# A change to a kernel

A Trainium2 kernel in Tile for eight cores. Each change is traced through the code before it is run; then its result is given, and at the end why.

## The inputs

From the reference program:

~~~python
kernel_name = 'mk_adj_ffn_d1_adj_r2_20ecc3'
~~~

The reference program's inputs, by name, type and shape, before any split over the cores:

~~~text
x: bfloat16 [128, 128, 128]
adj: bfloat16 [128, 128, 128]
L0_gnn_e_weight: bfloat16 [128, 128]
L0_gnn_Wx: bfloat16 [128, 128]
L0_gnn_Wh: bfloat16 [128, 128]
L0_gnn_b: bfloat16 [128]
L0_ffn_gate_w: bfloat16 [128, 16]
L0_ffn_gate_b: bfloat16 [16]
L0_ffn_w1: bfloat16 [16, 128, 256]
L0_ffn_b1: bfloat16 [16, 256]
L0_ffn_w2: bfloat16 [16, 256, 128]
L0_ffn_b2: bfloat16 [16, 128]
L0_ffn_gamma: bfloat16 [128]
L0_ffn_beta: bfloat16 [128]
~~~

## The kernel

This version passes the check below.

~~~python
import contextlib
from concourse import mybir, masks
import concourse.bass as bass
BF = mybir.dt.bfloat16
F32 = mybir.dt.float32
ALU = mybir.AluOpType
ACTF = mybir.ActivationFunctionType
ENG = mybir.EngineType
NB = 16
L = 128
D = 128
NE = 16
S = 8
NCH = L // S
SP_ = 32
NA = 10
NXP = 5
NSEM = 16
def input_shard_spec():
    cores = ("core_a", "core_b", "hbm")
    return {"x": (cores, None, None), "adj": (cores, None, None)}
def kernel(tc, ins, outs):
    nc = tc.nc
    x, adj = ins["x"], ins["adj"]
    out = outs[0]
    st = contextlib.ExitStack()
    with st:
        st.enter_context(tc.manual_schedule())
        cst = st.enter_context(tc.tile_pool(name="cst", bufs=1))
        wk = st.enter_context(tc.tile_pool(name="wk", bufs=3))
        big = st.enter_context(tc.tile_pool(name="big", bufs=3))
        hp = st.enter_context(tc.tile_pool(name="hp", bufs=5))
        dr = st.enter_context(tc.tile_pool(name="dr", bufs=3, space=bass.MemoryType.DRAM))
        ppx = st.enter_context(tc.tile_pool(name="ppx", bufs=2, space=bass.MemoryType.PSUM))
        ppz = st.enter_context(tc.tile_pool(name="ppz", bufs=3, space=bass.MemoryType.PSUM))
        ppo = st.enter_context(tc.tile_pool(name="ppo", bufs=2, space=bass.MemoryType.PSUM))
        ppt = st.enter_context(tc.tile_pool(name="ppt", bufs=1, space=bass.MemoryType.PSUM))
        x_l = cst.tile([128, NB, D], BF, name="x_l")
        g_l = cst.tile([128, NB, L], BF, name="g_l")
        ew = cst.tile([128, 128], BF, name="ew")
        wx = cst.tile([128, 128], BF, name="wx")
        wh = cst.tile([128, 128], BF, name="wh")
        bvec = cst.tile([128, 1], BF, name="bvec")
        gw = cst.tile([128, NE], BF, name="gw")
        b2 = cst.tile([128, D], BF, name="b2")
        gam = cst.tile([128, D], BF, name="gam")
        bet = cst.tile([128, D], BF, name="bet")
        gbt = cst.tile([128, NE], BF, name="gbt")
        w1 = cst.tile([128, NE, 256], BF, name="w1")
        w1a = cst.tile([128, NE, 256], BF, name="w1a")
        x_t = cst.tile([128, NCH, D], BF, name="x_t")
        w2 = cst.tile([128, NE, 2, D], BF, name="w2")
        def ld_x(c):
            def f():
                nc.sync.dma_start(out=x_t[:, c, :], in_=x[:, c * S:(c + 1) * S, :].rearrange("b t d -> b (t d)"))
            return f
        for q in range(4):
            bs = slice(q * 4, q * 4 + 4)
            nc.sync.dma_start(out=x_l[:, bs, :], in_=x[bs].rearrange("b l d -> l b d"))
            nc.sync.dma_start(out=g_l[:, bs, :], in_=adj[bs].rearrange("b l d -> l b d"))
        nc.scalar.dma_start(out=ew[:], in_=ins["L0_gnn_e_weight"][:, :])
        nc.scalar.dma_start(out=wx[:], in_=ins["L0_gnn_Wx"][:, :])
        warm = cst.tile([128, 1], F32, name="warm")
        nc.vector.memset(warm[:], 0.0)
        nc.scalar.activation(warm[:], warm[:], ACTF.Tanh)
        nc.sync.dma_start(out=bvec[:], in_=ins["L0_gnn_b"][:].rearrange("(p o) -> p o", o=1))
        nc.sync.dma_start(out=wh[:], in_=ins["L0_gnn_Wh"][:, :])
        nc.sync.dma_start(out=gw[:], in_=ins["L0_ffn_gate_w"][:, :])
        for c in range(8):
            ld_x(c)()
        nc.sync.dma_start(out=w1[:], in_=ins["L0_ffn_w1"].rearrange("e h f -> h e f"))
        nc.sync.dma_start(out=w1a[127:128, :, :], in_=ins["L0_ffn_b1"].rearrange("(o e) f -> o e f", o=1))
        nc.sync.dma_start(out=gbt[:], in_=ins["L0_ffn_gate_b"][:].partition_broadcast(128))
        nc.sync.dma_start(out=bet[:], in_=ins["L0_ffn_beta"][:].partition_broadcast(128))
        for c in range(8, NCH):
            ld_x(c)()
        nc.sync.dma_start(out=w2[:], in_=ins["L0_ffn_w2"].rearrange("e (a p) h -> p e a h", p=128))
        nc.vector.memset(b2[:], 0.0)
        nc.sync.dma_start(out=b2[0:NE, :], in_=ins["L0_ffn_b2"][:, :])
        nc.sync.dma_start(out=gam[:], in_=ins["L0_ffn_gamma"][:].partition_broadcast(128))
        idf = cst.tile([128, 128], F32, name="idf")
        masks.make_identity(nc, idf[:])
        half = cst.tile([128, 4], F32, name="half")
        nc.gpsimd.memset(half[:], 0.5)
        nhalf = cst.tile([128, 1], F32, name="nhalf")
        nc.gpsimd.memset(nhalf[:], -0.5)
        h0 = cst.tile([128, NB], BF, name="h0")
        nc.vector.memset(h0[:], 0.0)
        ones = cst.tile([128, 512], BF, name="ones")
        nc.vector.memset(ones[:], 1.0)
        Gp = [cst.tile([128, 128], BF, name=f"Gp{i}") for i in range(2)]
        xa = [cst.tile([128, 128], BF, name=f"xa{i}") for i in range(2)]
        for i in range(2):
            nc.vector.memset(Gp[i][:], 0.0)
            nc.vector.memset(xa[i][:], 1.0)
        cmat = cst.tile([128, 128], BF, name="cmat")
        nc.vector.tensor_scalar(cmat[:], idf[:], 1.0 / 128, None, ALU.subtract)
        idb = cst.tile([128, 128], BF, name="idb")
        nc.vector.tensor_copy(idb[:], idf[:])
        amat = cst.tile([128, 128], BF, name="amat")
        nc.gpsimd.affine_select(out=amat[:], in_=idb[:], compare_op=ALU.is_ge, fill=-1.0, base=126,
                                pattern=[[0, 128]], channel_multiplier=-1)
        rmat = cst.tile([128, 128], BF, name="rmat")
        nc.vector.tensor_copy(rmat[:], idb[:])
        nc.vector.memset(rmat[:, 127:128], -1.0)
        nc.gpsimd.affine_select(out=rmat[:], in_=rmat[:], compare_op=ALU.is_ge, fill=0.0, base=126,
                                pattern=[[0, 128]], channel_multiplier=-1)
        bdiag = cst.tile([128, 128], BF, name="bdiag")
        igh = cst.tile([128, 128 + NE], BF, name="igh")
        nc.vector.tensor_copy(igh[:, 0:128], idf[:])
        gl = cst.tile([128, NE], BF, name="gl")
        W = cst.tile([128, 128], BF, name="W")
        xT = cst.tile([128, NCH, 128], BF, name="xT")
        P_sb = cst.tile([128, L, NB], BF, name="P_sb")
        def rsq(o, v):
            nc.gpsimd.tensor_scalar(o, v, 1e-5, None, ALU.add)
            nc.gpsimd.tensor_tensor(o, o, nhalf[:], ALU.pow)
        pst = {}
        def fuse_w():
            p_e = ppt.tile([128, 128], F32, name="pt", tag="pt")
            nc.tensor.matmul(p_e[:], lhsT=ew[:], rhs=cmat[:], start=True, stop=True)
            ewT = cst.tile([128, 128], BF, name="ewT")
            nc.scalar.copy(ewT[:], p_e[:])
            p_w = ppt.tile([128, 128], F32, name="pt", tag="pt")
            nc.tensor.matmul(p_w[:], lhsT=ewT[:], rhs=wx[:], start=True, stop=True)
            nc.scalar.copy(W[:], p_w[:])
        def prep_stats(q):
            mv = wk.tile([128, 4, 2], F32, name="mv", bufs=4)
            sums = wk.tile([128, 4], F32, name="sums", bufs=4)
            rs = wk.tile([128, 4], F32, name="rs", bufs=4)
            pst[q] = mv, sums, rs
            stt = wk.tile([128, 4, 6], F32, name="stt", bufs=4)
            for j in range(4):
                nc.vector.bn_stats(stt[:, j, :], x_l[:, q * 4 + j, :])
            for j in range(4):
                nc.vector.bn_aggr(mv[:, j, :], stt[:, j, :])
            nc.gpsimd.tensor_scalar(rs[:], mv[:, :, 1], 1e-5, None, ALU.add)
            nc.gpsimd.tensor_tensor(rs[:], rs[:], half[:], ALU.pow)
            for j in range(4):
                junk = wk.tile([128, L], BF, name="junk")
                nc.scalar.activation(junk[:], g_l[:, q * 4 + j, :], ACTF.Copy, accum_out=sums[:, j:j + 1])
        def prep_agg(q):
            bs = slice(q * 4, q * 4 + 4)
            mv, sums, rs = pst[q]
            ri = wk.tile([128, 4], F32, name="ri", bufs=4)
            nc.vector.scalar_tensor_tensor(ri[:], sums[:], 1e-7, rs[:], ALU.max, ALU.mult)
            rr = wk.tile([128, 4], F32, name="rr", bufs=4)
            nc.vector.reciprocal(rr[:], ri[:])
            pz = ppz.tile([128, 4, 128], F32, name="pz", tag="pz")
            xs = wk.tile([128, 4, D], BF, name="xs", bufs=4)
            nc.vector.tensor_tensor(xs[:], x_l[:, bs, :], rr[:].unsqueeze(2).to_broadcast([128, 4, D]), ALU.mult)
            for j in range(4):
                nc.tensor.matmul(pz[:, j, :], lhsT=xs[:, j, :], rhs=g_l[:, q * 4 + j, :], start=True, stop=True)
            if q < 3:
                nc.scalar.copy(P_sb[:, :, bs], pz[:].rearrange("p b m -> p m b"))
            else:
                nc.scalar.copy(P_sb[:, 0:SP_, bs], pz[:, :, 0:SP_].rearrange("p b m -> p m b"))
                nc.vector.tensor_copy(P_sb[:, SP_:, bs], pz[:, :, SP_:].rearrange("p b m -> p m b"))
        yT = {}
        psx = {}
        def scan_bias(k):
            def f():
                p = ppx.tile([128, SP_, NB], F32, name="px", tag="px")
                psx[k] = p
                nc.tensor.matmul(p[:], lhsT=bdiag[:], rhs=ones[:], start=True, stop=False, skip_group_check=True)
            return f
        def scan_pre(k, lo=0, hi=SP_):
            def f():
                nc.tensor.matmul(psx[k][:, lo:hi, :], lhsT=W[:], rhs=P_sb[:, k * SP_ + lo:k * SP_ + hi, :],
                                 start=False, stop=False, skip_group_check=True)
            return f
        prep_stats(0)
        prep_stats(1)
        fuse_w()
        prep_agg(0)
        prep_stats(2)
        prep_agg(1)
        prep_stats(3)
        nc.vector.tensor_scalar(bdiag[:], idf[:], bvec[:, 0:1], None, ALU.mult)
        scan_bias(0)()
        prep_agg(2)
        prep_agg(3)
        units = []
        def add(key, fn):
            units.append((key, len(units), fn))
        def aug_gate():
            p = ppt.tile([128, NE], F32, name="pt", tag="pt")
            nc.tensor.matmul(p[:], lhsT=cmat[:], rhs=gw[:], start=True, stop=True)
            nc.vector.tensor_copy(igh[:, 128:], p[:])
            nc.vector.tensor_tensor(gl[:], p[:], igh[:, 128:], ALU.subtract)
        def aug_w1(e):
            def f():
                p = ppz.tile([128, 256], F32, name="pz", tag="pz")
                nc.tensor.matmul(p[:], lhsT=amat[:], rhs=w1[:, e, :], start=True, stop=True)
                nc.vector.tensor_copy(w1a[0:127, e, :], p[0:127, :])
            return f
        def tr_x(i):
            def f():
                p = ppz.tile([128, 4, 128], BF, name="pz", tag="pz")
                for j in range(4):
                    nc.tensor.transpose(p[:, j, :], x_t[:, 4 * i + j, :], idb[:])
                nc.vector.tensor_copy(xT[:, 4 * i:4 * i + 4, :], p[:])
            return f
        def scan_step(t):
            def f():
                c, tl = divmod(t, S)
                if tl == 0:
                    yT[c] = big.tile([128, NB, S], BF, name="yT", bufs=5)
                if t == 0:
                    hprev = h0[:]
                else:
                    pc, ptl = divmod(t - 1, S)
                    hprev = yT[pc][:, :, ptl]
                ps = psx[t // SP_][:, t % SP_, :]
                nc.tensor.matmul(ps, lhsT=wh[:], rhs=hprev, start=False, stop=True, skip_group_check=True)
            return f
        def scan_act(t):
            def f():
                c, tl = divmod(t, S)
                nc.scalar.activation(yT[c][:, :, tl], psx[t // SP_][:, t % SP_, :], ACTF.Tanh)
            return f
        TF = 5.0
        G8 = TF / 8
        ev = [dr.tile([8, 128, D], BF, name=f"ev{c}", bufs=1) for c in range(NCH)]
        osb = [cst.tile([128, D], BF, name=f"osb{c}") for c in range(NCH)]
        env = {c: {} for c in range(NCH)}
        cc = st.enter_context(tc.collective(replica_groups=[list(range(8))],
                                            shared_outs=[e[:] for e in ev], sems=NSEM))
        def stage_a(c, ab):
            e_ = env[c]
            def a0():
                p = ppt.tile([128, 128 + NE], F32, name="pt", tag="pt")
                yf = yT[c][:].rearrange("p b t -> p (b t)")
                pg = p[:, 128:]
                nc.tensor.matmul(p[:], lhsT=yf, rhs=igh[:], start=True, stop=False, skip_group_check=True)
                nc.tensor.matmul(pg, lhsT=yf, rhs=gl[:], start=False, stop=False, skip_group_check=True)
                nc.tensor.matmul(pg, lhsT=xT[:, c, :], rhs=igh[:, 128:], start=False, stop=False, skip_group_check=True)
                nc.tensor.matmul(pg, lhsT=xT[:, c, :], rhs=gl[:], start=False, stop=True, skip_group_check=True)
                e_["p"] = p
            def a1():
                x1 = e_["x1"] = wk.tile([128, D], F32, name="x1", bufs=3)
                nc.vector.tensor_tensor(x1[:], e_["p"][:, 0:128], x_t[:, c, :], ALU.add)
            def a1b():
                pg = e_["pg"] = wk.tile([128, NE], F32, name="pg")
                nc.scalar.copy(pg[:], e_["p"][:, 128:])
            def a2():
                stt = e_["st"] = wk.tile([128, 6], F32, name="st1")
                nc.vector.bn_stats(stt[:], e_["x1"][:])
            def a3():
                mv = e_["mv"] = wk.tile([128, 2], F32, name="mv1")
                nc.vector.bn_aggr(mv[:], e_["st"][:])
            def a4():
                r = e_["r"] = wk.tile([128, 1], F32, name="r1")
                rsq(r[:], e_["mv"][:, 1:2])
            def a4b():
                e_["x1b"] = wk.tile([128, D], F32, name="x1b", bufs=6)
                nc.gpsimd.tensor_tensor(e_["x1b"][:], e_["x1"][:], bet[:], ALU.add)
            def a5():
                lg = e_["lg"] = wk.tile([128, NE], F32, name="lg")
                nc.vector.scalar_tensor_tensor(lg[:], e_["pg"][:], e_["r"][:, 0:1], gbt[:], ALU.mult, ALU.add)
            def a6():
                mx = e_["mx"] = wk.tile([128, 8], F32, name="mx")
                nc.vector.max(mx[:], e_["lg"][:])
            def a7():
                nc.vector.tensor_scalar(xa[c % 2][:, 0:127], e_["x1"][:, 0:127], e_["mv"][:, 0:1], e_["r"][:, 0:1],
                                        ALU.subtract, ALU.mult)
            def a8():
                ctr = e_["ctr"] = wk.tile([128, 1], F32, name="ctr")
                mx = e_["mx"]
                nc.vector.tensor_scalar(ctr[:], mx[:, 0:1], mx[:, 1:2], -0.5, ALU.add, ALU.mult)
            def a9():
                msk = e_["msk"] = wk.tile([128, NE], F32, name="msk")
                nc.vector.tensor_scalar(msk[:], e_["lg"][:], e_["mx"][:, 1:2], 0.5, ALU.is_ge, ALU.mult)
            def a10():
                th = e_["th"] = wk.tile([128, NE], F32, name="th")
                nc.scalar.activation(th[:], e_["lg"][:], ACTF.Tanh, bias=e_["ctr"][:, 0:1])
            def a11():
                nc.vector.scalar_tensor_tensor(Gp[c % 2][:, 0:NE], e_["th"][:], 1.0, e_["msk"][:], ALU.add, ALU.mult)
            def a12():
                p2 = ppt.tile([128, 128], BF, name="pt", tag="pt")
                nc.tensor.transpose(p2[:], xa[c % 2][:], idb[:])
                e_["p2"] = p2
            def a13():
                e_["xaT"] = big.tile([128, 128], BF, name="xaT", bufs=5)
                nc.scalar.copy(e_["xaT"][:], e_["p2"][:])
            def a14():
                p = ppt.tile([128, 128], BF, name="pt", tag="pt")
                nc.tensor.transpose(p[:], Gp[c % 2][:], idb[:])
                e_["p3"] = p
            def a15():
                e_["GT"] = big.tile([128, 128], BF, name="GT", bufs=5)
                nc.vector.tensor_copy(e_["GT"][:], e_["p3"][:])
            def a16():
                wbc = e_["wbc"] = big.tile([128, NE, 128], BF, name="wbc", bufs=3)
                scr = dr.tile([NE, 128], BF, name="scr")
                nc.sync.dma_start(out=scr[:], in_=e_["GT"][0:NE, :])
                nc.sync.dma_start(out=wbc[:].rearrange("p e t -> p (e t)"),
                                  in_=scr[:].rearrange("e t -> (e t)").partition_broadcast(128))
            fast = ((0.05, a0), (0.4, a1), (0.38, a1b), (0.65, a2), (0.95, a3), (1.15, a4), (1.9, a4b), (2.1, a5),
                    (2.35, a6), (2.4, a7), (2.7, a8), (2.75, a9), (2.95, a10), (2.9, a12), (3.2, a13), (3.4, a11),
                    (3.6, a14), (3.8, a15), (4.1, a16))
            slots = ((3.3, a0), (4.0, a1), (3.7, a1b), (4.65, a2), (5.0, a3), (5.2, a4), (7.8, a4b), (7.15, a5),
                     (7.5, a6), (7.65, a7), (8.1, a8), (8.3, a9), (9.04, a10), (8.4, a12), (9.4, a13), (10.0, a11),
                     (10.4, a14), (10.9, a15), (11.3, a16))
            for (d, f), (ds, _) in zip(fast, slots):
                add(ab + d if c < 3 else slot(8 * (c - 3) + ds), f)
        def XS(c, i):
            def f():
                if i == 0:
                    env[c]["xs"] = big.tile([128, NA, 128], BF, name="xse", bufs=3)
                en, a, b = ((nc.gpsimd, 0, 2), (nc.gpsimd, 2, NXP), (nc.vector, NXP, NA))[i]
                en.tensor_tensor(env[c]["xs"][:, a:b, :], env[c]["wbc"][:, a:b, :],
                                 env[c]["xaT"][:].unsqueeze(1).to_broadcast([128, b - a, 128]), ALU.mult)
            return f
        ga = []
        for i in range(0, NA, 2):
            ga.append(("A", [(i, 0), (i, 1), (i + 1, 0), (i + 1, 1)]))
        d0 = NA
        gd = [("D", [(d0 + k, 0) for k in range(4)]), ("D", [(d0 + k, 1) for k in range(4)]),
              ("D", [(d0 + 4, 0), (d0 + 5, 0), (d0 + 4, 1), (d0 + 5, 1)])]
        groups = [gd[0], ga[0], gd[1], ga[1], ga[2], gd[2], ga[3], ga[4]]
        def Z(c, g, k):
            def f():
                kind, blk = groups[g]
                e_ = env[c]
                if k == 0:
                    e_["pz", g] = ppz.tile([128, 4, 128], F32, name="pz", tag="pz")
                    e_["h", g] = hp.tile([128, 4, 128], BF, name="h")
                pz, h = e_["pz", g], e_["h", g]
                lo, hi = 2 * k, 2 * k + 2
                for j in range(lo, hi):
                    e, f_ = blk[j]
                    rhs = e_["xaT"][:] if kind == "D" else e_["xs"][:, e, :]
                    nc.tensor.matmul(pz[:, j, :], lhsT=w1a[:, e, f_ * 128:(f_ + 1) * 128], rhs=rhs,
                                     start=True, stop=True)
            return f
        def RELU(c, g, k):
            def f():
                kind, blk = groups[g]
                e_ = env[c]
                pz, h = e_["pz", g], e_["h", g]
                e0 = blk[0][0]
                if kind == "A":
                    nc.scalar.activation(h[:, 2 * k:2 * k + 2, :], pz[:, 2 * k:2 * k + 2, :], ACTF.Relu)
                elif blk[0][1] != blk[3][1]:
                    nc.vector.scalar_tensor_tensor(h[:, 2 * k:2 * k + 2, :], pz[:, 2 * k:2 * k + 2, :], 0.0,
                                                   e_["wbc"][:, e0:e0 + 2, :], ALU.max, ALU.mult)
                elif k == 0:
                    nc.vector.scalar_tensor_tensor(h[:], pz[:], 0.0, e_["wbc"][:, e0:e0 + 4, :], ALU.max, ALU.mult)
            return f
        def M2(c, g, k):
            def f():
                kind, blk = groups[g]
                e_ = env[c]
                if g == 0 and k == 0:
                    e_["po"] = ppo.tile([128, D], F32, name="po")
                po = e_["po"][:]
                if g == 0 and k == 0:
                    nc.tensor.matmul(po, lhsT=e_["GT"][:], rhs=b2[:], start=True, stop=False, skip_group_check=True)
                    nc.tensor.matmul(po, lhsT=e_["xaT"][:], rhs=rmat[:], start=False, stop=False,
                                     skip_group_check=True)
                h = e_["h", g]
                for j in (2 * k, 2 * k + 1):
                    e, f_ = blk[j]
                    nc.tensor.matmul(po, lhsT=h[:, j, :], rhs=w2[:, e, f_, :],
                                     start=False, stop=(g == 7 and j == 3), skip_group_check=True)
            return f
        def stage_o(c, lb):
            e_ = env[c]
            def l0():
                y2 = e_["y2"] = wk.tile([128, D], F32, name="y2")
                nc.scalar.copy(y2[:], e_["po"][:])
            def l1():
                stt = e_["st2"] = wk.tile([128, 6], F32, name="st2")
                nc.vector.bn_stats(stt[:], e_["y2"][:])
            def l2():
                mv = e_["mv2"] = wk.tile([128, 2], F32, name="mv2")
                nc.vector.bn_aggr(mv[:], e_["st2"][:])
            def l3():
                r = e_["r2"] = wk.tile([128, 1], F32, name="r2")
                rsq(r[:], e_["mv2"][:, 1:2])
            def l4():
                o1 = e_["o1"] = wk.tile([128, D], F32, name="o1")
                nc.vector.scalar_tensor_tensor(o1[:], e_["y2"][:], e_["mv2"][:, 0:1], gam[:],
                                               ALU.subtract, ALU.mult)
            def l5():
                nc.vector.scalar_tensor_tensor(osb[c][:], e_["o1"][:], e_["r2"][:, 0:1], e_["x1b"][:],
                                               ALU.mult, ALU.add)
            for d, f in ((11.3, l0), (12.35, l1), (13.05, l2), (13.35, l4), (14.6, l3), (16.6, l5), (17.3, SEND(c)),
                         (26, STORE(c))):
                add(lb + G8 * d, f)
        pend = {}
        def SEND(c):
            def f():
                k = c * NSEM // NCH
                pend[k] = pend.get(k, 0) + cc.remote_dma_broadcast_einops(
                    ev[c][:], osb[c][:], remote_sem=cc.sems[k], repeat="R p f -> S R p f")
                if c == NCH - 1 or (c + 1) * NSEM // NCH != k:
                    cc.wait_inc(cc.sems[k], pend[k], acquire=[ev[d][:] for d in range(NCH) if d * NSEM // NCH == k])
            return f
        def STORE(c):
            def f():
                nc.sync.dma_start(out=out[:, c * S:(c + 1) * S, :].rearrange("n t d -> n (t d)"),
                                  in_=ev[c][:].rearrange("r (b t) d -> (r b) (t d)", t=S))
            return f
        T0 = 0.455
        f0 = S * T0 + 9.8
        n0 = int(f0 / T0)
        def slot(x):
            return f0 + G8 * x
        def ts(n):
            return n * T0 if n <= n0 else slot(n - n0 + 0.47)
        add(-0.5, scan_pre(0, 0, 8))
        add(-0.1, scan_pre(0, 8, SP_))
        add(-0.05, aug_gate)
        for i in range(4):
            add(0.1 + i * 2.5, tr_x(i))
        for i in range(16):
            add((1.5 + i * 0.45), aug_w1((i + 10) % 16))
        for k in range(1, L // SP_):
            add(ts(k * SP_) - 6, scan_bias(k))
            add(ts(k * SP_) - 5, scan_pre(k))
        for t in range(L):
            add(ts(t), scan_step(t))
            add(ts(t) + (0.2 if t <= n0 else 0.41 * G8), scan_act(t))
        for c in range(NCH):
            fb = f0 + c * TF
            ab = ts((c + 1) * S) + 0.35 * min(c, 2)
            stage_a(c, ab)
            for i in range(2):
                add(max(ab + 9.0, fb - 5 * G8) + 0.9 * i, XS(c, i))
            add(fb + 2.2 * G8, XS(c, 2))
            for g in range(8):
                for k in range(2):
                    add(fb + G8 * (g + 1.02 + 0.42 * k), RELU(c, g, k))
                    add(fb + G8 * (g + k / 2), Z(c, g, k))
                    add(fb + G8 * (g + 3.25 + k / 2), M2(c, g, k))
            stage_o(c, fb)
        units.sort(key=lambda u: (u[0], u[1]))
        for _, _, fn in units:
            fn()
~~~

## The check

Each version is built for the chip and then run in the instruction-level simulator with its race detector on. The run must end, and the outputs must be finite and agree with the reference within bounds. A version can fail by a data race, a semaphore race, a deadlock, NaN or inf, wrong values, a read of memory that it has not written, or a refusal by the build. The simulator fills memory that was never written with NaN and refuses most reads of bytes that still belong to an earlier tile. Tile gives a tile its slot at its first write; tiles of one tag take their slots in the order in which the code first writes them, while other ready work may be reordered; a deadlock over slots is found when the kernel is built.

## Change 1, to the kernel above

~~~diff
--- before.py
+++ after.py
@@ -301,7 +301,7 @@
                     (3.6, a14), (3.8, a15), (4.1, a16))
             slots = ((3.3, a0), (4.0, a1), (3.7, a1b), (4.65, a2), (5.0, a3), (5.2, a4), (7.8, a4b), (7.15, a5),
                      (7.5, a6), (7.65, a7), (8.1, a8), (8.3, a9), (9.04, a10), (8.4, a12), (9.4, a13), (10.0, a11),
-                     (10.4, a14), (10.9, a15), (11.3, a16))
+                     (11.5, a14), (12.0, a15), (12.3, a16))
             for (d, f), (ds, _) in zip(fast, slots):
                 add(ab + d if c < 3 else slot(8 * (c - 3) + ds), f)
         def XS(c, i):
@@ -428,7 +428,7 @@
             ab = ts((c + 1) * S) + 0.35 * min(c, 2)
             stage_a(c, ab)
             for i in range(2):
-                add(max(ab + 9.0, fb - 5 * G8) + 0.9 * i, XS(c, i))
+                add(max(ab + 9.0, fb - 4 * G8) + 0.9 * i, XS(c, i))
             add(fb + 2.2 * G8, XS(c, 2))
             for g in range(8):
                 for k in range(2):
~~~

### Trace

1. Hunk 1 moves three entries of `slots`, used for `c >= 3`: `a14` from 10.4 to 11.5, `a15` from 10.9 to 12.0, `a16` from 11.3 to 12.3. These touch PSUM tag "pt" (pool `ppt`, bufs=1), `GT`, `wbc` and `scr`. Hunk 2 moves `XS(c, 0)` and `XS(c, 1)` from `fb - 5 * G8` to `fb - 4 * G8`; it touches tag `xse`, `wbc` and `xaT`. Shapes and operands are unchanged.

2. Units are sorted by `(u[0], u[1])`, the key and then the insertion number, and emitted under `tc.manual_schedule()`. Values: T0=0.455, f0=3.64+9.8=13.44, n0=29, G8=0.625. Stage A of chunk c sits at `slot(8 * (c - 3) + ds)`, so chunk c+1 follows exactly 8 slot units later.

3. Order of "pt" users before the change, in units relative to c: `a0` 3.3, its readers `a1b` 3.7 and `a1` 4.0, `a12` 8.4, reader `a13` 9.4, `a14` 10.4, reader `a15` 10.9, then the next chunk's `a0` at 11.3. Each tile's last reader was emitted before the next tile's first write, which suits a single slot.

4. After the change: `a0(c+1)` 11.3, `a14(c)` 11.5, `a1b(c+1)` 11.7, then `a15(c)` 12.0 and `a1(c+1)` 8+4.0=12.0. Can `a14(c)` take its slot? `p = ppt.tile([128, 128], BF, name="pt", tag="pt")` is first written after `a0(c+1)` has claimed the one slot. That slot frees only after `nc.scalar.copy(pg[:], e_["p"][:, 128:])` and `nc.vector.tensor_tensor(x1[:], e_["p"][:, 0:128], x_t[:, c, :], ALU.add)` of chunk c+1. Both come later in the emitted order.

5. Is this only a late wait, with other engines able to finish? On ScalarE, `a1b(c+1)` needs only `a0(c+1)`, already ahead of the stalled PE transpose, so that read can complete. On VectorE the order of `a15(c)` and `a1(c+1)` decides.

6. First trip, c=3: `a15(3)` has key slot(8*0+12.0)=slot(12.0); `a1(4)` has slot(8*1+4.0)=slot(12.0). The float arguments are exactly equal, so the keys tie. The insertion number breaks the tie: `stage_a(3, ab)` runs before `stage_a(4, ab)`, so `a15(3)` precedes `a1(4)`. The Trainium skill's PSUM page states that VectorE's queue is strict FIFO.

7. The cycle: `a15(3)` on VectorE reads `p3`, so it waits for the transpose of `a14(3)`. That transpose waits for the "pt" slot held by chunk 4's `p`. That `p` is released only after `a1(4)`, which stands behind `a15(3)` on VectorE. No member can start. Middle trip c=9: slot(48+12)=slot(60) against slot(56+4)=slot(60), the same tie. Last pair c=14 and 15: slot(100) against slot(96+4), again the same. Chunk 15 alone has no successor.

8. Could the fast chunks escape or break earlier? `a14(2)` is at ab+3.6 with ab=10.92+0.7=11.62, so 15.22, and `a15(2)` is at 15.42; `a0(3)` is at 13.44+2.06=15.50. That order is intact, so the trouble begins at c=3.

9. Might reordering rescue it? If the unready `a15(3)` were passed by the ready `a1(4)`, the slot would free. The kernel opens `tc.manual_schedule()` and hand-sorts every unit, so the written order reads as the engine order; the body of that mode is not printed.

10. Hunk 2: for c=3, `fb - 4 * G8` is slot(20), while `a16(3)` is slot(12.3), so `wbc` and `xaT` are written before `XS` reads them. `Z` of group 1 first reads `xs` at slot(25), after `XS(c, 1)` at about slot(21.4). For c=0 the maximum is ab+9.0=12.64 against 10.94, unchanged. Tag `xse` has 3 slots and one tile per chunk of 8 units. This hunk is harmless.

11. `a16(c)` at 12.3 follows `a15(c)` at 12.0, and `GT` with 5 slots is not reused early. Memory totals do not change.

12. Weighing: the slot cycle over the single "pt" buffer is present for every c from 3 to 14 and does not depend on timing. No data error can come first, because the dependencies are tracked and the slot is withheld. The forecast is a deadlock, likely found when the build allocates slots; the remaining doubt is the scheduler's freedom to move `a1(c+1)` forward.

Verdict before the run: it deadlocks (chance of passing: 5 in 100).

### Result

The version deadlocked.

~~~text
concourse.bass_interp.DeadlockException: Deadlock detected!
Tile pt_872 (needed by I-873, InstMatmult from kernel.py::288) is waiting for a slot of tag 'pt' (without tag= or offset=, a tile's tag is its name) of pool 'ppt' (bufs=1); all of that tag's slots are held by pt_863.
If the tiles on a line above must be live at the same time, raise bufs= for their tag or give some of them another tag.
Core 0, ins I-876, InstMatmult from kernel.py::365 deadlocked waiting for instruction I-873, InstMatmult from kernel.py::288 to start in instruction I-876
Core 0, ins I-877, InstMatmult from kernel.py::365 deadlocked waiting for instruction I-876, InstMatmult from kernel.py::365 to start in instruction I-877
Core 0, ins I-881, InstMatmult from kernel.py::334 deadlocked waiting for instruction I-877, InstMatmult from kernel.py::365 to start in instruction I-881
Core 0, ins I-882, InstMatmult from kernel.py::334 deadlocked waiting for instruction I-881, InstMatmult from kernel.py::334 to start in instruction I-882
Core 0, ins I-886, InstTensorCopy from kernel.py::292 deadlocked waiting for instruction I-873, InstMatmult from kernel.py::288 to complete in instruction I-886
Core 0, ins I-888, InstTensorTensor from kernel.py::242 deadlocked waiting for instruction I-886, InstTensorCopy from kernel.py::292 to start in instruction I-888
Core 0, ins I-890, InstMatmult from kernel.py::365 deadlocked waiting for instruction I-882, InstMatmult from kernel.py::334 to start in instruction I-890
Core 0, ins I-890, InstMatmult from kernel.py::365 deadlocked waiting for instruction I-877, InstMatmult from kernel.py::365 to start in instruction I-890
Core 0, ins I-894, InstDMACopy from kernel.py::296 deadlocked waiting for instruction I-886, InstTensorCopy from concourse/k
~~~

## Trying a fix

Steps 6 and 7 hold. I-873 (line 288) is `a14`, needing pt_872; pt_863 is the next chunk's `a0` tile. I-886 (line 292) is `a15`, and I-888 (line 242) is `a1` behind it. Both `a14` and `a15` must follow `a1` at 12.0, before the next `a12` at 16.4.

~~~diff
--- before.py
+++ after.py
@@ -302,5 +302,5 @@
             slots = ((3.3, a0), (4.0, a1), (3.7, a1b), (4.65, a2), (5.0, a3), (5.2, a4), (7.8, a4b), (7.15, a5),
                      (7.5, a6), (7.65, a7), (8.1, a8), (8.3, a9), (9.04, a10), (8.4, a12), (9.4, a13), (10.0, a11),
-                     (11.5, a14), (12.0, a15), (12.3, a16))
+                     (12.1, a14), (12.2, a15), (12.3, a16))
             for (d, f), (ds, _) in zip(fast, slots):
                 add(ab + d if c < 3 else slot(8 * (c - 3) + ds), f)
~~~

The order becomes `a0` 11.3, `a1b` 11.7, `a1` 12.0, `a14` 12.1, `a15` 12.2, `a16` 12.3, then `a12` 16.4. Each reader of a "pt" tile now precedes the next tile's first write, for every chunk from 3 on. The fast chunks end with `a15(2)` at 15.42, before `a0(3)` at 15.50. No space is added; `wbc` and `GT` are still written before slot 20. A second hidden cycle looks unlikely. Chance of passing: 94 in 100.

The patched version passed the check.

The run confirms that the new order builds and passes the check; the patched version was not run on a chip. The patch cures the fault. It keeps `a16` at 12.3 and the XS move, which no run tested alone, but gives up 11.5 for `a14` and 12.0 for `a15`. "must follow `a1` at 12.0" is too strong: by the keys, both could also stand between `a11` at 10.0, which writes the `Gp` tile that `a14` reads, and the next `a0` at 11.3.

## Why change 1 failed

The check's text decides it: a tile takes its slot at its first write, and `ppt` has `bufs=1`, so the holder's last reads must be able to finish before the next "pt" tile is written, without waiting on that tile. Before the change `a14` at 10.4 and `a15` at 10.9 both stood before the next chunk's `a0` at 11.3, so the slot was free again when that `a0` came.

On a chip. The build stops while the instructions are being ordered, so no program exists and nothing reaches a chip.

The trace in hindsight. The forecast was right, and by the real cause. Steps 4, 6 and 7 decided it. The ties recount: slot(12), slot(60) and slot(100), and 15.22, 15.42 and 15.50 in step 8.

Step 9 rested on the unprinted body of `tc.manual_schedule()`. The line "waiting for instruction I-886 ... to start in instruction I-888" settles that doubt: the order on VectorE was kept. The XS move cleared in step 10 is not blamed by the message, and it stands unaltered in the patched version, which passed.

To carry over. When a hand-keyed schedule moves a write to a tag with `bufs=1`, list every writer and last reader of that tag across neighbouring chunks by key, resolving ties by insertion number, and check that each last reader precedes the next first write, or can finish without waiting on that write, either directly or through an instruction ahead of it in its engine's queue.
